# A change to a kernel

A Trainium2 kernel in Tile. Each change is traced through the code before it is run; then its result is given, and at the end why.

## The inputs

From the reference program:

~~~python
kernel_name = 'mk_xattn_seq_d4_seqx_r4_3fb1d8'
~~~

The reference program's inputs, by name, type and shape:

~~~text
x: float32 [16, 100, 512]
ctx_2048: float32 [16, 361, 512]
mask_Bx1xSxS2_ff0: float32 [16, 1, 100, 361]
mask_BxS2_bf1: bool [16, 361]
L0_xattn_Wq: float32 [512, 512]
L0_xattn_bq: float32 [512]
L0_xattn_Wk: float32 [512, 128]
L0_xattn_bk: float32 [128]
L0_xattn_Wv: float32 [512, 128]
L0_xattn_bv: float32 [128]
L0_xattn_Wo: float32 [512, 512]
L0_xattn_bo: float32 [512]
L0_xattn_gamma: float32 [512]
L0_xattn_beta: float32 [512]
L1_xattn_ln1_w: float32 [512]
L1_xattn_ln1_b: float32 [512]
L1_xattn_ln2_w: float32 [512]
L1_xattn_ln2_b: float32 [512]
L1_xattn_maa_x: float32 [512]
L1_xattn_maa_w1: float32 [512, 160]
L1_xattn_maa_w2: float32 [5, 32, 512]
L1_xattn_maa_stack: float32 [1, 5, 512]
L1_xattn_time_decay: float32 [512]
L1_xattn_td_w1: float32 [512, 64]
L1_xattn_td_w2: float32 [64, 512]
L1_xattn_u: float32 [32, 16, 1]
L1_xattn_Wr: float32 [512, 512]
L1_xattn_Wk: float32 [512, 512]
L1_xattn_Wv: float32 [512, 512]
L1_xattn_Wg: float32 [512, 512]
L1_xattn_Wo: float32 [512, 512]
L1_xattn_gn_w: float32 [512]
L1_xattn_gn_b: float32 [512]
L1_xattn_ffn_maa_k: float32 [512]
L1_xattn_ffn_maa_r: float32 [512]
L1_xattn_Wfk: float32 [512, 512]
L1_xattn_Wfr: float32 [512, 512]
L1_xattn_Wfv: float32 [512, 512]
L2_xattn_ln1_w: float32 [512]
L2_xattn_ln1_b: float32 [512]
L2_xattn_q_w: float32 [512, 512]
L2_xattn_q_b: float32 [512]
L2_xattn_k_w: float32 [512, 512]
L2_xattn_k_b: float32 [512]
L2_xattn_v_w: float32 [512, 512]
L2_xattn_v_b: float32 [512]
L2_xattn_cproj_w: float32 [512, 512]
L2_xattn_cproj_b: float32 [512]
L2_xattn_ln2_w: float32 [512]
L2_xattn_ln2_b: float32 [512]
L2_xattn_fc_w: float32 [512, 2048]
L2_xattn_fc_b: float32 [2048]
L2_xattn_proj_w: float32 [2048, 512]
L2_xattn_proj_b: float32 [512]
L3_xattn_ln1_w: float32 [512]
L3_xattn_ln1_b: float32 [512]
L3_xattn_ln2_w: float32 [512]
L3_xattn_ln2_b: float32 [512]
L3_xattn_maa_x: float32 [512]
L3_xattn_maa_w1: float32 [512, 160]
L3_xattn_maa_w2: float32 [5, 32, 512]
L3_xattn_maa_stack: float32 [1, 5, 512]
L3_xattn_time_decay: float32 [512]
L3_xattn_td_w1: float32 [512, 64]
L3_xattn_td_w2: float32 [64, 512]
L3_xattn_u: float32 [32, 16, 1]
L3_xattn_Wr: float32 [512, 512]
L3_xattn_Wk: float32 [512, 512]
L3_xattn_Wv: float32 [512, 512]
L3_xattn_Wg: float32 [512, 512]
L3_xattn_Wo: float32 [512, 512]
L3_xattn_gn_w: float32 [512]
L3_xattn_gn_b: float32 [512]
L3_xattn_ffn_maa_k: float32 [512]
L3_xattn_ffn_maa_r: float32 [512]
L3_xattn_Wfk: float32 [512, 512]
L3_xattn_Wfr: float32 [512, 512]
L3_xattn_Wfv: float32 [512, 512]
~~~

## The kernel

This version passes the check below. Parts that the changes do not touch are left out, as marked.

~~~python
from contextlib import ExitStack
from itertools import cycle
import concourse.bass as bass
import concourse.tile as tile
from concourse import mybir
from concourse.masks import make_identity
from concourse._compat import with_exitstack
F32 = mybir.dt.float32
U8 = mybir.dt.uint8
AF = mybir.ActivationFunctionType
ALU = mybir.AluOpType
AX = mybir.AxisListType
B, L, E, S2 = 16, 100, 512, 361
NC = E // 128
G = 4
NG = B // G
T = G * L
# ... lines 18 to 27 left out
def xattn_sequence(ctx: ExitStack, tc: tile.TileContext, d: dict, out: bass.AP):
# ... lines 29 to 32 left out
    wring = ctx.enter_context(tc.tile_pool(name="wring", bufs=5))
    def psum_bank(es, name, bufs):
        pool = es.enter_context(tc.tile_pool(name=name, bufs=bufs, space=PSUM))
        return lambda n: pool.tile([128, 512], F32, tag="mm", name=n)
# ... lines 37 to 49 left out
    class InOrder:
        def __init__(self, engine):
            self.engine = engine
        def __getattr__(self, name):
            op = getattr(self.engine, name)
            return lambda *args, **kw: tc.keep_in_program_order(op(*args, **kw))
    vector, scalar, gpsimd, sync = map(InOrder, (nc.vector, nc.scalar, nc.gpsimd, nc.sync))
    def mm(**kw):
        pin(nc.tensor.matmul(**kw))
    def turn(out, in_, ident):
        pin(nc.tensor.transpose(out, in_, ident))
    def project_pinned(ps, lhs, rhs, n=NC):
        for c in range(n):
            mm(out=ps, lhsT=lhs(c), rhs=rhs(c), start=(c == 0), stop=(c == n - 1))
    class Filler:
        def __init__(self):
            self.pieces, self.later, self.open, self.closed, self.slot = [], [], None, None, 0
        def add(self, us, slot, fn, then=None, delay=1, chain=None):
            self.pieces.append((us, slot, fn, then, delay, chain))
# ... lines 69 to 85 left out
        def take(self, piece):
# ... lines 87 to 95 left out
            elif then:
# ... lines 97 to 107 left out
        def carry(self, slots):
            self.pieces = [(us, s - slots, *rest) for us, s, *rest in self.pieces]
            self.later = [(s - slots, fn) for s, fn in self.later]
            self.closed = None if self.closed is None else self.closed - slots
# ... lines 112 to 115 left out
    class Slots:
        def __init__(self, banks):
            self.now, self.due, self.turns, self.readers = 0, {}, cycle(banks), {}
        def defer(self, k, fn):
            todo = [fn]
            once = lambda: todo and todo.pop()()
            self.due.setdefault(self.now + k, []).append(once)
            return once
        def begin(self):
            for fn in self.due.pop(self.now, []):
                fn()
        def bank(self):
            t = next(self.turns)
            self.readers.pop(id(t), lambda: None)()
            return t
        def read_later(self, bank, fn):
            once = self.readers[id(bank)] = self.defer(1, fn)
            return once
# ... lines 134 to 152 left out
    def ln_to_channels(pool, g, w, bb, dst, eps, name, bank):
# ... lines 154 to 156 left out
        for i in range(G):
            t = pool.tile([L, E], F32, tag="xn", bufs=G + 1, name=f"xn_{name}_{i}")
            nc.vector.tensor_scalar(
                t, rows[i], mv[:, i, 0:1], rstd[:, i : i + 1], ALU.subtract, ALU.mult
# ... lines 161 to 172 left out
    def layer0(next_weights):
        with ExitStack() as es:
            one = es.enter_context(tc.tile_pool(name="l0_one", bufs=1))
# ... lines 176 to 182 left out
            vec = one.tile([128, 6], F32, name="l0_vec")
            bq, bk, bv = vec[:, 0:4], vec[:, 4:5], vec[:, 5:6]
# ... lines 185 to 187 left out
            kb = one.tile([128, 2], F32, name="l0_kb")
# ... lines 189 to 211 left out
            def chain(fill, us, slot, ps, lhs, rhs, then, n=NC, delay=1):
                bank_of = []
                key = object()
                def step(c):
                    if c == 0:
                        bank_of.append(ps())
                    mm(out=bank_of[0][1], lhsT=lhs(c), rhs=rhs(c), start=(c == 0), stop=(c == n - 1))
# ... lines 219 to 238 left out
            def keys(fill, b, slot=0):
# ... lines 240 to 243 left out
                def then(t):
                    for par in range(2):
                        scalar.activation(
                            live[b]["kz"][:, par, :], t[:, :S2], AF.Identity,
                            bias=kb[:, par : par + 1], scale=par01[:, par : par + 1],
# ... lines 249 to 253 left out
            def values(fill, b, slot=0):
# ... lines 255 to 282 left out
            def maxima(b, x):
# ... lines 284 to 286 left out
                sl = slice(b % G * L, (b % G + 1) * L)
                ss = [score() for r in range(4)]
                for r in BURST:
                    rs = slice(32 * r, 32 * r + 32)
                    mm(
                        out=ss[r][:L, :S2], lhsT=qz[rs, q, sl], rhs=kz[rs, par, :],
# ... lines 293 to 308 left out
            def weights(fill, b, k):
# ... lines 310 to 312 left out
                sl = slice(b % G * L, (b % G + 1) * L)
                pt = t["pt"][k] = two.tile([KW, 4, T], F32, tag="pt", bufs=7, name=f"pt0_{b}_{k}")
                st = [score() for r in range(4)]
                for r in BURST:
                    rs = slice(32 * r, 32 * r + 32)
                    mm(
                        out=st[r][:KW, :T], lhsT=t["kz"][rs, par, k0 : k0 + KW],
                        rhs=qzs[b // G][rs, :, sl], start=True, stop=False,
                    )
                for r in range(4):
                    rs = slice(32 * r, 32 * r + 32)
                    mm(
                        out=st[r][:KW, :T], lhsT=msel[rs, par, :], rhs=t["nx"][rs, :],
                        start=False, stop=True,
                    )
                for r in range(4):
                    vector.tensor_tensor(
                        pt[:, r, :].rearrange("p (q t) -> p q t", t=L),
                        st[r][:KW, :T].rearrange("p (q t) -> p q t", t=L),
                        t["maskT"][:, j, None, :].to_broadcast([KW, 4, L]), ALU.add,
                    )
                def exp():
# ... lines 335 to 338 left out
                    elif j == 2:
# ... lines 340 to 343 left out
            def attend(fill, b, k, slot):
                par, j = k // 3, k % 3
                n = KEYS[j][1]
                def step():
                    if k == 0:
                        live[b]["acc"] = ps_acc.tile([128, 512], F32, tag="acc", name=f"acc_{b}")
                    for r in range(4):
                        rs = slice(32 * r, 32 * r + 32)
                        mm(
                            out=live[b]["acc"][rs, :T], lhsT=vzs[b % 2][:n, j, par, rs],
# ... lines 354 to 356 left out
            def sums(fill, b, par, slot):
                def step(q):
                    for r in range(4):
                        rs = slice(32 * r, 32 * r + 32)
                        mm(
                            out=live[b]["acc"][rs, T : T + L], lhsT=osel[:, 4 * par + q, :],
# ... lines 363 to 375 left out
            def divide(fill, b, slot):
                rb = []
                def step():
                    rb.append(bank(f"rb_{b}"))
                    for q in range(4):
                        mm(
# ... lines 382 to 384 left out
                def then():
                    y = live[b]["y"]
                    vector.tensor_tensor(y, rb[0][:, :T], y, ALU.mult)
                fill.add(1.0, slot, step, then, 1, object())
            def output(fill, b, slot):
# ... lines 390 to 398 left out
                def scaled():
                    v, mv, rstd = st["v"], st["mv"], st["rstd"]
                    vector.tensor_scalar(
                        v, v, mv[:, 0, 0:1], rstd[:, 0:1], ALU.subtract, ALU.mult
                    )
                    gpsimd.tensor_tensor(v, v, rows[:, 1, :], ALU.mult)
                    gpsimd.tensor_tensor(xb[b], v, rows[:, 2, :], ALU.add)
                    del live[b]
# ... lines 407 to 412 left out
            nc.sync.dma_start(out=vec, in_=d["L0_vec"])
# ... lines 414 to 421 left out
            vector.tensor_scalar(bqs, bq, 0.25, None, ALU.mult)
            vector.tensor_scalar(kb, par01, bk, None, ALU.mult)
            m2 = one.tile([128, 2], F32, name="l0_m2")
            vector.tensor_reduce(m2, i32[:, 0:2, :], AX.X, ALU.add)
            vector.tensor_copy(msel, m2[:, :, None].to_broadcast([128, 2, KW]))
            for t in nms + vzs + [osel]:
                gpsimd.memset(t, 0.0)
            for i in range(8):
                gpsimd.memset(osel[:, i, i : i + 1], 1.0)
                vector.tensor_copy(
                    rsel[:, i % 4, :].rearrange("p (r h c) -> p h r c", h=2, c=16)[:, i // 4],
                    i32[:, i, :, None].to_broadcast([128, 4, 16]),
# ... lines 434 to 441 left out
            values(fill, 0)
            keys(fill, 1)
            turn_mask(fill, 1)
            values(fill, 1)
# ... lines 446 to 451 left out
            project_pinned(ps[:L, :], lambda q: bv.to_broadcast([128, L]), lambda q: wo[:, q, :])
            vector.tensor_tensor(rows[:, 0, :], ps[:L, :], rows[:, 0, :], ALU.add)
            ORDER = ["S0", "S1", "T0", "S2", "T1", "S3", "T2", "S4", "T3", "S5", "T4", "S6", "T5", "S7"]
            for b in range(B):
# ... lines 456 to 459 left out
                if bi == 0 and g + 1 < NG:
# ... lines 461 to 469 left out
                if more and prev:
                    values(fill, b + 1, 2)
# ... lines 472 to 480 left out
                if bi < 3 and g + 1 < NG:
                    for q in ((0, 1), (2,), (3,))[bi]:
                        queries(fill, g + 1, q, 4)
                share = fill.total() / len(ORDER)
                due = 0.0
                for slot, (kind, i) in enumerate(ORDER):
                    fill.slot = slot
                    if kind == "T":
                        weights(fill, b, int(i))
                    elif more:
                        maxima(b + 1, int(i))
                    if slot == 0:
                        fill.close()
                        turn_maxima(b)
                    due = fill.run(slot, due + share)
                fill.carry(len(ORDER))
                if b == 1:
                    next_weights()
            attend(fill, B - 1, 5, 0)
            sums(fill, B - 1, 0, 0)
            sums(fill, B - 1, 1, 0)
            divide(fill, B - 1, 1)
            output(fill, B - 1, 2)
            for slot in range(8):
                fill.run(slot, 100.0)
            fill.drain()
    def rwkv_vecs(pool, n):
        t = pool.tile([128, len(RWKV_VECS), NC], F32, tag="vec", name=f"vec_{n}")
        nc.sync.dma_start(out=t, in_=d[f"L{n}_vec"])
        return {k: t[:, i, :] for i, k in enumerate(RWKV_VECS)}
    def rwkv(n, ws, next_weights, last):
        with ExitStack() as es:
            one = es.enter_context(tc.tile_pool(name=f"l{n}a_one", bufs=1))
            two = es.enter_context(tc.tile_pool(name=f"l{n}a_two", bufs=2))
            dram = es.enter_context(
                tc.tile_pool(name=f"l{n}a_dram", bufs=2, space=bass.MemoryType.DRAM)
# ... lines 517 to 523 stand in the diff
            w2a = one.tile([128, E], F32, name="maa_w2a")
            nc.sync.dma_start(out=w2a, in_=d[f"L{n}_maa_w2"][0:128, :])
            w2b = one.tile([96, E], F32, name="td_maa_w2")
            nc.sync.dma_start(out=w2b[:64], in_=d[f"L{n}_td_w2"])
            nc.sync.dma_start(out=w2b[64:], in_=d[f"L{n}_maa_w2"][128:160, :])
            td1 = one.tile([128, NC, 64], F32, name="td_w1")
            nc.sync.dma_start(out=td1, in_=d[f"L{n}_td_w1"].rearrange("(c p) n -> p c n", p=128))
            st01 = one.tile([128, NC, B, 2], F32, name="st01")
            nc.sync.dma_start(out=st01, in_=d["st01"])
            s0 = two.tile([128, NC, B, 16], F32, tag="xm", bufs=3, name="s0")
            nc.sync.dma_start(out=s0, in_=d["s0"])
            for k in ("Wk", "Wv", "Wr", "Wg", "Wo"):
                if k not in ws:
                    ws[k] = load_w(d[f"L{n}_{k}"], f"l{n}_{k}")
            gwb = one.tile([128, 2, NC], F32, name="gwb")
            nc.vector.tensor_scalar(gwb[:, 0, :], vec["gn_w"], 0.5, None, ALU.mult)
            nc.vector.tensor_scalar(gwb[:, 1, :], vec["gn_b"], 0.5, None, ALU.mult)
            eps = one.tile([128, 1], F32, name="eps")
            nc.gpsimd.memset(eps, 1e-5)
            ones = one.tile([128, 128], F32, name="ones")
            nc.vector.tensor_copy(
                ones.rearrange("p (h i) -> p h i", i=16),
                heads8[:, :, None].to_broadcast([128, 8, 16]),
            )
            mean = one.tile([128, 128], F32, name="mean")
            nc.vector.tensor_scalar(mean, ones, 1.0 / 16, None, ALU.mult)
            center = one.tile([128, 128], F32, name="center")
            nc.vector.tensor_tensor(center, ident, mean, ALU.subtract)
            hq = one.tile([128, 2, 4], F32, name="hq")
            nc.vector.tensor_reduce(hq, ident.rearrange("p (h i q) -> p h q i", h=2, q=4), AX.X, ALU.add)
            share = one.tile([128, 2], F32, name="share")
            nc.vector.tensor_reduce(share, hq, AX.X, ALU.add)
            nc.vector.tensor_scalar(share, share, -1.0 / 16, None, ALU.mult)
            gat = one.tile([128, 4, 32], F32, name="gat")
            nc.gpsimd.memset(gat, 0.0)
            for jg in range(4):
                nc.vector.tensor_copy(
                    gat[:, jg, :].rearrange("p (h g q) -> p g h q", g=4, q=4)[:, jg], hq
                )
                nc.vector.tensor_tensor(
                    gat[:, jg, :].rearrange("p (h j) -> p h j", j=16),
                    gat[:, jg, :].rearrange("p (h j) -> p h j", j=16),
                    share[:, :, None].to_broadcast([128, 2, 16]), ALU.add,
                )
# ... lines 568 to 573 stand in the diff
                nc.vector.tensor_copy(fold[:, q, :].rearrange("p (s q) -> p q s", q=4)[:, q], pair)
            for r in range(4):
                rs = slice(32 * r, 32 * r + 32)
                ps = slots.bank()
                for c in range(NC):
                    for q in range(4):
                        mm(
                            out=ps[:, c * 64 : (c + 1) * 64], lhsT=fold[rs, q, :],
                            rhs=s0[rs, c].rearrange("p b (g q) -> p q g b", q=4)[:, q],
                            start=(q == 0), stop=(q == 3),
# ... lines 584 to 589 stand in the diff
            begun = []
            added = {g: [] for g in range(NG)}
            cm = {}
            nws = {}
            def following(u):
                return next(
                    (p for p in pieces if (p[2] is begun[0] if begun else p[1] <= u)), None
                )
            def piece(us, fn, slot=-1000, tag=None):
                pieces.append((us, slot, fn, tag))
            def take(p):
                pieces.remove(p)
                p[2]()
                return p[0]
            def through(tag):
                while any(p[3] == tag for p in pieces):
                    take(following(1 << 20))
            def ln_apply(st, rows, xn, nm):
                def root():
                    ve = two.tile([L, G], F32, tag="ve", name=f"ve_{nm}")
                    rstd = st["rstd"] = two.tile([L, G], F32, tag="rstd", name=f"rstd_{nm}")
                    shift = st["shift"] = two.tile([L, G], F32, tag="shift", name=f"shift_{nm}")
                    gpsimd.tensor_scalar(ve, st["mv"][:, :, 1], 1e-5, None, ALU.add)
                    gpsimd.tensor_tensor(rstd, ve, mhalf[:L, :G], ALU.pow)
                    gpsimd.tensor_tensor(ve, st["mv"][:, :, 0], rstd, ALU.mult)
                    gpsimd.tensor_scalar(shift, ve, -1.0, None, ALU.mult)
                def normed(i):
                    t = stage(f"xn_{nm}_{i}")
                    scalar.activation(
                        t[:L, :], rows[i], AF.Identity, bias=st["shift"][:, i : i + 1],
                        scale=st["rstd"][:, i : i + 1],
                    )
                    xn.append(t)
                return root, normed
            def chain(us, slot, tag, before, ps, lhs, rhs, read):
                bank = []
                def half(i):
                    if i == 0:
                        for fn in before:
                            fn()
                        bank.append(slots.bank())
# ... lines 631 to 633 left out
                    for c in (2 * i, 2 * i + 1):
                        mm(out=ps(bank[0]), lhsT=lhs(c), rhs=rhs(c), start=(c == 0), stop=(c == NC - 1))
# ... lines 636 to 640 left out
            def rows_of(g, t, c):
                if t == "g":
                    return [(slice(0, 128), put[g][t][c].rearrange("r p t -> (r p) t"))]
                rows = put[g][t][1:] if t == "v" else put[g][t]
                rows = rows[c * 128 * T : (c + 1) * 128 * T].rearrange("(p r t) -> r p t", r=4, t=T)
                return [(slice(32 * r, 32 * r + 32), rows[r]) for r in range(4)]
            def projections(g, base):
# ... lines 648 to 675 left out
                def turned(c):
                    tiles()
                    ps = slots.bank()
# ... lines 679 to 682 left out
                    scalar.activation(
                        xa(c), steps(ps[:, :T]), AF.Identity,
                        bias=vec["ln1_b"][:, c : c + 1], scale=vec["ln1_w"][:, c : c + 1],
                    )
                    sx = st["sx"]
                    gpsimd.tensor_tensor(
                        steps(sx[:, c, :]), st["ext"][:, c, :, 0:L], xa(c), ALU.subtract
                    )
                    def mix_x():
                        t = two.tile([128, T], F32, tag="tm", bufs=4, name=f"sm_{nm}_{c}")
                        scalar.mul(t, sx[:, c, :], vec["maa_x"][:, c : c + 1])
                        gpsimd.tensor_tensor(steps(st["xm"][:, c, :]), steps(t), xa(c), ALU.add)
                    soon.append(slots.defer(1, mix_x))
                def inner(lo, hi):
                    p0, z = (0, "z0") if lo == 0 else (64, "tz")
                    rs = slice(p0, p0 + hi - lo)
                    chain(
                        2.7, late, None, soon, lambda ps: ps[rs, :T], lambda c: w1[:, c, lo:hi],
                        lambda c: st["xm"][:, c, :],
                        lambda ps: scalar.activation(st[z][rs, :], ps[rs, :T], AF.Tanh),
                    )
                def mixed(f, c):
                    if c == 0:
                        xj[f] = two.tile([128, NC, T], F32, tag="xm", bufs=3, name=f"xj_{nm}_{f}")
                    ps = slots.bank()
                    cols = slice(c * 128, (c + 1) * 128)
                    rs = slice(32 * f, 32 * f + 32) if f < 4 else slice(64, 96)
                    w, z = (w2a, st["z0"]) if f < 4 else (w2b, st["tz"])
                    mm(out=ps[:, :T], lhsT=w[rs, cols], rhs=z[rs, :], start=True, stop=True)
                    def read():
                        tm = two.tile([128, T], F32, tag="tm", bufs=4, name=f"tm_{nm}_{f}_{c}")
                        vector.scalar_tensor_tensor(
                            tm, ps[:, :T], vec[f"stack{f}"][:, c : c + 1], st["sx"][:, c, :], ALU.add, ALU.mult
                        )
                        gpsimd.tensor_tensor(steps(xj[f][:, c, :]), steps(tm), xa(c), ALU.add)
                    mixes[f].append(slots.read_later(ps, read))
                def linear(f, w, co, read, tag):
                    before = mixes[f] if f >= 0 else soon
                    x = lambda c: xj[f][:, c, :] if f >= 0 else st["xm"][:, c, :]
                    chain(2.7, late, tag, before, lambda ps: ps[:, :T],
                          lambda c: w[:, c, co * 128 : (co + 1) * 128], x, read)
                def plain(f, w, t, co):
                    def read(ps):
                        out = stage(f"{t}_{nm}_{co}")
                        scalar.copy(out[:, :T], ps[:, :T])
                        store(t, co, out[:, :T])
                    linear(f, ws[w], co, read, ("in", g))
                def decay_in():
                    chain(
                        2.7, late, None, mixes[1], lambda ps: ps[:64, :T], lambda c: td1[:, c, :],
                        lambda c: xj[1][:, c, :],
                        lambda ps: scalar.activation(st["tz"][:64, :], ps[:64, :T], AF.Tanh),
                    )
                def decay(co):
                    ps = slots.bank()
                    mm(
                        out=ps[:, :T], lhsT=w2b[:64, co * 128 : (co + 1) * 128], rhs=st["tz"][:64, :],
                        start=True, stop=True,
                    )
                    ew = two.tile([128, T], F32, tag="tm", bufs=4, name=f"ew_{nm}_{co}")
                    scalar.activation(
                        ew, ps[:, :T], AF.Exp, bias=vec["time_decay"][:, co : co + 1], scale=1.0
                    )
                    wd = stage(f"wd_{nm}_{co}")[:, :T]
                    gpsimd.memset(steps(wd)[:, :, 0:1], 0.0)
                    scalar.activation(steps(wd)[:, :, 1:L], steps(ew)[:, :, 0 : L - 1], AF.Exp, scale=-1.0)
                    store("w", co, wd)
                def gate(co):
                    def read(ps):
                        th = two.tile([128, T], F32, tag="tm", bufs=4, name=f"th_{nm}_{co}")
                        scalar.activation(th, ps[:, :T], AF.Tanh, scale=0.5)
                        def product():
                            g2 = stage(f"g2_{nm}_{co}")[:, :T]
                            vector.scalar_tensor_tensor(g2, th, 1.0, ps[:, :T], ALU.add, ALU.mult)
                            store("g", co, g2)
                        slots.read_later(ps, product)
                    linear(4, ws["Wg"], co, read, None)
                for i in range(G):
                    piece(0.0, lambda i=i: stats(i), base - 7 + i)
                piece(0.0, root, base - 3)
                for i in range(G):
# ... lines 764 to 793 left out
            def channels(g, slot):
# ... lines 795 to 804 left out
                def turned(c):
# ... lines 806 to 811 left out
                    ps = slots.bank()
# ... lines 813 to 815 left out
                    scalar.activation(
                        xc, steps(ps[:, :T]), AF.Identity,
                        bias=vec["ln2_b"][:, c : c + 1], scale=vec["ln2_w"][:, c : c + 1],
                    )
                    gpsimd.tensor_tensor(
                        steps(st["sx"][:, c, :]), st["ext"][:, c, :, 0:L], xc, ALU.subtract
                    )
                    def mix():
                        for k, m in (("xk", "ffn_maa_k"), ("xr", "ffn_maa_r")):
                            t = two.tile([128, T], F32, tag="tm", bufs=4, name=f"m{k}_{nm}_{c}")
                            scalar.mul(t, st["sx"][:, c, :], vec[m][:, c : c + 1])
                            gpsimd.tensor_tensor(steps(st[k][:, c, :]), steps(t), xc, ALU.add)
                    soon.append(slots.defer(1, mix))
                def keys(co):
# ... lines 830 to 835 left out
                    chain(
                        2.7, slot, None, soon, lambda ps: ps[:, :T],
                        lambda c: cm["Wfk"][:, c, co * 128 : (co + 1) * 128], lambda c: st["xk"][:, c, :], read,
                    )
                def gates_of(i):
# ... lines 841 to 843 left out
                    chain(
                        3.45, slot, None, [], lambda ps: ps[:L, :],
                        lambda c: st["xr"][:, c, i * L : (i + 1) * L], lambda c: cm["Wfr"][:, c, :], read,
                    )
                def values(i):
                    b = g * G + i
                    def read(ps):
                        def add():
                            th = st[i]
                            vector.scalar_tensor_tensor(th, th, 1.0, ps[:L, :], ALU.add, ALU.mult)
                            vector.scalar_tensor_tensor(xb[b], th, 0.5, xb[b], ALU.mult, ALU.add)
                            if last:
                                sync.dma_start(out=out[b], in_=xb[b])
                        slots.read_later(ps, add)
                    chain(
                        3.45, slot, None, [], lambda ps: ps[:L, :],
                        lambda c: st["kk"][:, c, i * L : (i + 1) * L], lambda c: cm["Wfv"][:, c, :], read,
                    )
                def written(fn):
                    rest, pieces[:] = pieces[:], []
                    fn()
                    got, pieces[:] = pieces[:], rest
                    return got
                some = lambda fn, n: written(lambda: [piece(0.01, lambda i=i: fn(i), slot) for i in range(n)])
                root, normed = ln_apply(st, [xb[g * G + i] for i in range(G)], xn, nm)
                return {
                    "stats": some(stats, G) + written(lambda: piece(0.01, root, slot)),
                    "normed": some(normed, G),
                    "turned": written(lambda: [piece(0.45, lambda c=c: turned(c), slot) for c in range(NC)]),
                    "first": written(lambda: [keys(co) for co in range(NC)] + [gates_of(0), values(0)]),
                    "second": written(lambda: [gates_of(1), values(1), gates_of(2), gates_of(3)]),
                    "third": written(lambda: values(2)),
                    "fourth": written(lambda: values(3)),
                }
            def channel_stream(groups, slot):
                got = []
                parts = [channels(g, slot) for g in groups]
                for k in ("stats", "normed", "turned"):
                    got += parts[0][k]
                for p, q in zip(parts, parts[1:] + [{"stats": [], "normed": [], "turned": []}]):
                    got += p["first"] + q["stats"] + p["second"] + q["normed"]
# ... lines 885 to 905 stand in the diff
                        out=rep[t], in_=bass.AP(x.tensor, n0, [[4 * T, 32], [0, 4], [1, 2 * T]])
                    )
            def bonus(C, part):
# ... lines 909 to 916 stand in the diff
                    t["bonus"] = slots.read_later(
                        ps, lambda: vector.tensor_tensor(t["rk"], ps[:, :T], t["v"], ALU.mult)
                    )
                else:
                    t["bonus"]()
                    for r in range(4):
# ... lines 923 to 933 stand in the diff
                    sync.dma_start(
                        out=a[64 * h : 64 * h + 64],
                        in_=bass.AP(v.tensor, n0, [[0, 16], [4 * T, 4], [1, 2 * T]]),
                    )
            def first(u):
# ... lines 939 to 971 stand in the diff
                t, c = chunks[C], C % NC
                og = t["og"] = two.tile([128, T], F32, tag="og", bufs=1, name=f"og_{n}_{C}")
                sq = two.tile([128, T], F32, tag="sq", bufs=1, name=f"sq_{n}_{C}")
                scalar.copy(og, acc[:, :T])
                scalar.activation(sq, acc[:, :T], AF.Square)
                def variance():
                    ps = slots.bank()
                    mm(out=ps[:, :T], lhsT=mean, rhs=sq, start=True, stop=True)
                    scalar.activation(sq, ps[:, :T], AF.Ln, bias=eps, scale=1.0)
                    scalar.activation(sq, sq, AF.Exp, scale=-0.5)
                def scaled():
                    scalar.activation(
                        og, og, AF.Identity, bias=gwb[:, 1, c : c + 1], scale=gwb[:, 0, c : c + 1]
                    )
                parts = (
                    variance, lambda: gpsimd.tensor_tensor(og, og, sq, ALU.mult), scaled,
                    lambda: gpsimd.tensor_tensor(t["g"], t["g"], og, ALU.mult),
                )
                t["norm"] = [slots.defer(2 + i, fn) for i, fn in enumerate(parts)]
            def gates(C):
                g, c = C // NC, C % NC
                if c == 0 and g:
                    through(("wo", g - 1))
                chunks[C]["g"] = two.tile([128, T], F32, tag="gc", bufs=5, name=f"gc_{n}_{C}")
                sync.dma_start(out=chunks[C]["g"], in_=rows_of(g, "g", c)[0][1])
            def output(g, slot):
                rest, pieces[:] = pieces[:], []
                before = [lambda: [fn() for c in range(NC) for fn in chunks[NC * g + c]["norm"]]]
                for i in range(G):
                    x = xb[g * G + i]
                    def read(ps, x=x):
                        added[g].append(
                            slots.read_later(ps, lambda: vector.tensor_tensor(x, ps[:L, :], x, ALU.add))
                        )
                    chain(
                        3.45, slot, ("wo", g), before, lambda ps: ps[:L, :],
                        lambda c, i=i: chunks[NC * g + c]["g"][:, i * L : (i + 1) * L],
                        lambda c: ws["Wo"][:, c, :], read,
                    )
                pieces.extend(rest)
            UNITS = 32 * NG
            u, due = -42, 0.0
            while u < UNITS + 6 or pieces or slots.due:
                slots.now = u
                g = (u + 10) // 32
                if u % 32 == 22 and g + 1 < NG:
                    projections(g + 1, u + 7)
                elif u % 32 == 22 and g + 1 == NG:
                    pieces.extend(channel_stream(range(NG - 1), u + 7))
                elif u % 32 == 0 and u > 0:
                    if u == UNITS:
                        for i in range(len(pieces) - 4, len(pieces)):
                            pieces[i] = (pieces[i][0], u + 8, *pieces[i][2:])
                        rest = channel_stream([NG - 1], u + 8)
                        pieces[len(pieces) - 4 : len(pieces) - 4] = rest[: G + 1]
                        pieces.extend(rest[G + 1 :])
                    output(g - 1, u + 7)
                for k, at_u in (("Wfk", UNITS - 46), ("Wfr", UNITS - 40), ("Wfv", UNITS - 35)):
                    if 0 <= u - at_u < NC:
                        load_part(cm, n, k, u - at_u)
                if u >= UNITS and not nws and not any(p[3] == ("wo", NG - 1) for p in pieces):
                    nws.update(next_weights())
                unit = 0 <= u < UNITS
                if 0 <= u + 2 < UNITS:
# ... lines 1036 to 1046 stand in the diff
                        enter(C)
                    elif at == 5:
                        repeat(C, 0, "w")
# ... lines 1050 to 1069 stand in the diff
                    p = following(u)
                    if p is None:
                        break
                    due -= take(p)
                u += 1
            return nws
    def l2_vecs(pool):
        t = pool.tile([128, len(L2_VECS), NC], F32, tag="vec2", name="vec2")
        nc.sync.dma_start(out=t, in_=d["L2_vec"])
        return {k: t[:, i, :] for i, k in enumerate(L2_VECS)}
    def layer2_attention(ws, next_weights):
        with ExitStack() as es:
            one = es.enter_context(tc.tile_pool(name="l2a_one", bufs=1))
            two = es.enter_context(tc.tile_pool(name="l2a_two", bufs=2))
            score = psum_ring(es, "l2a_sc", 4)
            ps_acc = es.enter_context(tc.tile_pool(name="l2a_acc", bufs=1, space=PSUM))
            ps_misc = es.enter_context(tc.tile_pool(name="l2a_misc", bufs=1, space=PSUM))
            misc = lambda name: ps_misc.tile([128, 512], F32, tag="m", name=name)
            bank = psum_bank(es, "l2a_mm", 2)
            vec = l2_vecs(one)
            row = one.tile([L, E], F32, name="l2_cb")
            nc.sync.dma_start(out=row, in_=d["L2_cproj_b"].partition_broadcast(L))
            m8r = one.tile([B, S2], U8, name="m8r")
            nc.sync.dma_start(out=m8r, in_=d["mask1"])
            mfr = one.tile([B, S2], F32, name="mfr")
            m8T = one.tile([KW, 3, B], F32, name="m8T")
            scale = 1.0 / 32.0 ** 0.5
            ones = one.tile([128, KW], F32, name="l2_ones")
            nc.gpsimd.memset(ones, 1.0)
            nms = []
            for i in range(2):
                nm = one.tile([L, NC, 128], F32, name=f"nm2_{i}")
                nc.gpsimd.memset(nm, 0.0)
# ... lines 1103 to 1113 left out
            def normed(g):
# ... lines 1115 to 1117 left out
                for i in range(G):
                    t = two.tile([L, E], F32, tag="xn", bufs=G, name=f"xn_l2a_{g}_{i}")
                    nc.vector.tensor_scalar(
                        t, rows[i], mv[:, i, 0:1], rstd[:, i : i + 1], ALU.subtract, ALU.mult
# ... lines 1122 to 1124 left out
            def turn_rows(g, c):
# ... lines 1126 to 1131 left out
                nc.scalar.activation(
                    yT[:, c, :], ps[:, :T], AF.Identity,
                    bias=vec["ln1_b"][:, c : c + 1], scale=vec["ln1_w"][:, c : c + 1],
                )
            def queries(g, co):
# ... lines 1137 to 1143 left out
                nc.vector.tensor_scalar(
                    qTs[g][:, co, :], ps[:, :T], vec["q_b"][:, co : co + 1], scale, ALU.add, ALU.mult
                )
            def masks(b):
                t = live[b]
                m8 = t["m8"]
                some = t["some"] = two.tile([128, 2], F32, tag="some", name=f"some_{b}")
                nc.vector.tensor_reduce(some[:, 0:1], m8, AX.X, ALU.max)
                nc.vector.tensor_scalar(some[:, 1:2], some[:, 0:1], FLT_MAX, None, ALU.mult)
                t["mask"] = two.tile([L, S2], F32, tag="mask", name=f"mask2_{b}")
                nc.vector.tensor_scalar(
                    t["mask"], m8[:L], 1.0, some[:L, 1:2], ALU.subtract, ALU.mult
                )
                t["kmask"] = two.tile([KW, 3], F32, tag="kmask", bufs=3, name=f"kmask_{b}")
                nc.vector.tensor_scalar(
                    t["kmask"], m8T[:, :, b], 1.0, some[:KW, 1:2], ALU.subtract, ALU.mult
                )
                t["kbias"] = two.tile([128, NC], F32, tag="kbias", name=f"kbias_{b}")
                nc.vector.tensor_scalar(t["kbias"], vec["k_b"], some[:, 0:1], None, ALU.mult)
# ... lines 1163 to 1176 left out
            def values(b, j):
# ... lines 1178 to 1184 left out
            def maxima(b, c):
                t, qT = live[b], qTs[b // G]
                sl = slice(b % G * L, (b % G + 1) * L)
                ss = [score() for r in range(4)]
                for r in BURST:
                    rs = slice(32 * r, 32 * r + 32)
                    mm(
                        out=ss[r][:L, :S2], lhsT=qT[rs, c, sl], rhs=t["kT"][rs, c, :],
# ... lines 1193 to 1207 left out
            def weights(b, j):
                t, qT = live[b], qTs[b // G]
                k0 = KEYS[j][0]
                sl = slice(b % G * L, (b % G + 1) * L)
                st = [score() for r in range(4)]
                for r in BURST:
                    rs = slice(32 * r, 32 * r + 32)
                    mm(out=st[r][:KW, :T], lhsT=ones[rs, :], rhs=t["nx"][rs, :], start=True, stop=False)
                for c in range(NC):
                    for r in range(4):
                        rs = slice(32 * r, 32 * r + 32)
                        mm(
                            out=st[r][:KW, c * L : (c + 1) * L], lhsT=t["kT"][rs, c, k0 : k0 + KW],
                            rhs=qT[rs, c, sl], start=False, stop=(c == NC - 1),
# ... lines 1222 to 1231 left out
                elif j == 2:
                    n = KEYS[2][1]
                    nc.gpsimd.tensor_tensor(t["pa"][:n], t["pa"][:n], pt[:n], ALU.add)
            def attend(b):
                t = live[b]
                acc = t["acc"] = ps_acc.tile([128, 512], F32, tag="acc", name=f"av2_{b}")
                for c in range(NC):
                    for j, (_, n) in enumerate(KEYS):
                        for r in range(4):
                            h0 = 32 * r
                            mm(
# ... lines 1243 to 1247 left out
            def divide(b):
                t = live[b]
                sm = misc(f"sum2_{b}")
                for r in range(4):
                    mm(
# ... lines 1253 to 1257 left out
                nc.vector.tensor_tensor(y, t["acc"][:, :T], y, ALU.mult)
            def output(b):
# ... lines 1260 to 1265 left out
                del live[b]
# ... lines 1267 to 1277 left out
            for j in range(3):
                values(0, j)
# ... lines 1280 to 1288 left out
            project_pinned(
                ps[:L, :], lambda c: vec["v_b"][:, c : c + 1].to_broadcast([128, L]),
# ... lines 1291 to 1293 left out
            for b in range(B):
# ... lines 1295 to 1298 left out
                if b % G == 1 and g + 1 < NG:
# ... lines 1300 to 1302 left out
                if more:
                    values(b + 1, 0)
# ... lines 1305 to 1309 left out
                if more:
                    values(b + 1, 1)
                    maxima(b + 1, 0)
                    values(b + 1, 2)
# ... lines 1314 to 1329 left out
                if b % G == 1 and g + 1 < NG:
                    for c in range(NC):
                        turn_rows(g + 1, c)
                if b % G == 2 and g + 1 < NG:
# ... lines 1334 to 1341 left out
    def layer2_ffn(fc, next_weights):
        with ExitStack() as es:
            one = es.enter_context(tc.tile_pool(name="l2b_one", bufs=1))
# ... lines 1345 to 1352 left out
            vec = l2_vecs(one)
# ... lines 1354 to 1357 left out
            for g in range(NG):
                yT = two.tile([128, NC, T], F32, tag="yT", name=f"yTb_{g}")
                ln_to_channels(
                    two, g, vec["ln2_w"], vec["ln2_b"],
# ... lines 1362 to 1394 left out
                t = two.tile([128, 128], F32, tag="pr", name=f"pr_{g}")
# ... lines 1396 to 1407 left out
    def load_part(ws, layer, k, c):
        if c == 0:
            ws[k] = wring.tile([128, NC, 512], F32, tag="w", name=f"l{layer}_{k}")
        sync.dma_start(out=ws[k][:, c, :], in_=d[f"L{layer}_{k}"][c * 128 : (c + 1) * 128, :])
# ... lines 1412 to 1420 left out
def kernel(**inputs):
# ... lines 1422 to 1426 left out
    def chunks(v):
# ... lines 1428 to 1443 left out
    a["L0_vec"] = np.concatenate([bq, chunks(get(p + "bk")), chunks(get(p + "bv"))], axis=1)
    a["L0_rows"] = np.stack([get(p + "bo"), get(p + "gamma"), get(p + "beta")])
    for n in (1, 3):
        p = f"L{n}_xattn_"
        for k in ("Wr", "Wk", "Wv", "Wg", "Wo", "Wfk", "Wfr", "Wfv"):
# ... lines 1449 to 1453 left out
        a[f"L{n}_vec"] = np.stack(
            [
                chunks(stack[0, int(k[5:])] if k.startswith("stack") else get(p + k).reshape(E))
# ... lines 1457 to 1463 left out
    a["L2_vec"] = np.stack([chunks(get(p + k)) for k in L2_VECS], axis=1)
    a["L2_fc_b"] = chunks(get(p + "fc_b"))
# ... lines 1466 to 1476 left out
~~~

## The check

Each version is built for the chip and then run in the instruction-level simulator with its race detector on. The run must end, and the outputs must be finite and agree with the reference within bounds. A version can fail by a data race, a semaphore race, a deadlock, NaN or inf, wrong values, a read of memory that it has not written, or a refusal by the build. The simulator fills memory that was never written with NaN and refuses most reads of bytes that still belong to an earlier tile. Tile gives a tile its slot at its first write; tiles of one tag take their slots in the order in which the code first writes them, while other ready work may be reordered; a deadlock over slots is found when the kernel is built.

## Change 1, to the kernel above

~~~diff
--- before.py
+++ after.py
@@ -517,7 +517,9 @@
             )
             psum = es.enter_context(tc.tile_pool(name=f"l{n}a_ps", bufs=1, space=PSUM))
             acc = psum.tile([128, 512], F32, name="acc")
-            slots = Slots([psum.tile([128, 512], F32, name=f"mm{i}") for i in range(7)])
+            slots = Slots([psum.tile([128, 512], F32, name=f"mm{i}") for i in range(3)])
+            kbs = [psum.tile([128, 512], F32, name=f"kb{i}") for i in range(3)]
+            pr = psum.tile([128, 512], F32, name="pr")
             vec = rwkv_vecs(one, n)
             w1 = one.tile([128, NC, 160], F32, name="maa_w1")
             nc.sync.dma_start(out=w1, in_=d[f"L{n}_maa_w1"].rearrange("(c p) n -> p c n", p=128))
@@ -568,6 +570,10 @@
             s0r = one.tile([128, 4, NC, 4, B], F32, name="s0r")
             pair = one.tile([128, 32], F32, name="pair")
             nc.vector.tensor_reduce(pair, ident.rearrange("p (r s) -> p s r", s=32), AX.X, ALU.add)
+            rep4 = one.tile([128, 128], F32, name="rep4")
+            nc.vector.tensor_copy(
+                rep4.rearrange("p (s q) -> p s q", q=4), pair[:, :, None].to_broadcast([128, 32, 4])
+            )
             fold = two.tile([128, 4, 128], F32, tag="stage", bufs=6, name="fold")
             nc.gpsimd.memset(fold, 0.0)
             for q in range(4):
@@ -584,6 +590,8 @@
                         )
                 scalar.copy(s0r[:, r].rearrange("p c g b -> p (c g b)"), ps[:, : NC * 64])
             steps = lambda t: t.rearrange("p (b t) -> p b t", t=L)
+            for kb in kbs:
+                vector.memset(steps(kb[:, :T])[:, :, 0], 1.0)
             stage = lambda name: two.tile([128, 512], F32, tag="stage", bufs=6, name=name)
             put = {}
             pieces = []
@@ -885,21 +893,20 @@
                     got += p["third"] + q["turned"] + p["fourth"]
                 return got
             chunks = {}
-            products = {}
+            values, products = {}, {}
             def enter(C):
                 g, c = C // NC, C % NC
                 through(("in", g))
                 t = chunks[C] = {"rep": {}}
-                for k, bufs in (("v", 2), ("k", 1), ("r", 1)):
+                for k, bufs in (("v", 1), ("k", 2), ("r", 1)):
                     t[k] = two.tile([128, T], F32, tag=f"{k}c", bufs=bufs, name=f"{k}c_{n}_{C}")
                     for ps, rows in rows_of(g, k, c):
                         sync.dma_start(out=t[k][ps], in_=rows)
-                repeat(C, 0, "k")
             def repeat(C, rp, names):
                 g, c = C // NC, C % NC
                 rep = chunks[C]["rep"].setdefault(rp, {})
                 for t in names:
-                    rep[t] = two.tile([128, 2, T], F32, tag=f"{t}rep", bufs=3, name=f"{t}r_{n}_{C}_{rp}")
+                    rep[t] = two.tile([128, 2, T], F32, tag=f"{t}rep", bufs=2, name=f"{t}r_{n}_{C}_{rp}")
                     x = put[g][t]
                     n0 = x.offset + (c * 128 + 2 * rp) * T
                     sync.dma_start(
@@ -909,8 +916,8 @@
                 t, c = chunks[C], C % NC
                 if part == 0:
                     t["rk"] = two.tile([128, T], F32, tag="rk", bufs=1, name=f"rk_{n}_{C}")
-                    scalar.mul(t["k"], t["k"], vec["u"][:, c : c + 1])
-                    gpsimd.tensor_tensor(t["rk"], t["r"], t["k"], ALU.mult)
+                    scalar.mul(t["rk"], t["k"], vec["u"][:, c : c + 1])
+                    gpsimd.tensor_tensor(t["rk"], t["r"], t["rk"], ALU.mult)
                 elif part == 1:
                     ps = slots.bank()
                     mm(out=ps[:, :T], lhsT=ones, rhs=t["rk"], start=True, stop=True)
@@ -923,11 +930,11 @@
                         rs = slice(32 * r, 32 * r + 32)
                         mm(out=acc[rs, :T], lhsT=center[:, rs], rhs=t["rk"], start=True, stop=False)
             def where(u):
-                return u // 8, u % 8 // 2, u % 2
+                return u // 8, u % 4, u % 8 // 4
             def fetch(u):
                 C, jg, rp = where(u)
                 g, c = C // NC, C % NC
-                a = products[u] = two.tile([128, 2, T], F32, tag="a", bufs=6, name=f"a_{n}_{u}")
+                a = values[u] = two.tile([128, 2, T], F32, tag="vr", bufs=3, name=f"vr_{n}_{u}")
                 v = put[g]["v"]
                 for h in range(2):
                     n0 = v.offset + (c * 128 + 64 * h + 16 * jg + 2 * rp) * T
@@ -939,33 +946,33 @@
                 C, jg, rp = where(u)
                 g = C // NC
                 scalar.copy(
-                    products[u].rearrange("p r (b t) -> p r b t", t=L)[:, :, :, 0],
+                    values[u].rearrange("p r (b t) -> p r b t", t=L)[:, :, :, 0],
                     s0r[:, 2 * rp : 2 * rp + 2, C % NC, jg, g * G : (g + 1) * G],
                 )
-            def product(u):
-                C, jg, rp = where(u)
-                p4 = products[u].rearrange("p r (b t) -> p r b t", t=L)
-                vector.tensor_tensor(
-                    p4[:, :, :, 1:L], p4[:, :, :, 1:L],
-                    chunks[C]["rep"][rp]["k"].rearrange("p r (b t) -> p r b t", t=L)[:, :, :, 0 : L - 1],
-                    ALU.mult,
-                )
-            def scan(u):
+            def keys_of(C, r):
+                rs = slice(32 * r, 32 * r + 32)
+                mm(
+                    out=steps(kbs[(4 * C + r) % 3][:, :T])[:, :, 1:L], lhsT=rep4[rs, :],
+                    rhs=steps(chunks[C]["k"][rs, :])[:, :, 0 : L - 1], start=True, stop=True,
+                )
+            def recurrence(u):
                 C, jg, rp = where(u)
                 rep = chunks[C]["rep"][rp]
-                a = products[u]
+                a = products[u] = two.tile([128, 2, T], F32, tag="a", bufs=8, name=f"a_{n}_{u}")
                 for i in range(2):
-                    vector.tensor_tensor_scan(a[:, i, :], rep["w"][:, i, :], a[:, i, :], 0.0, ALU.mult, ALU.add)
+                    kb = kbs[(4 * C + 2 * rp + i) % 3]
+                    vector.tensor_tensor(pr[:, :T], values[u][:, i, :], kb[:, :T], ALU.mult)
+                    vector.tensor_tensor_scan(a[:, i, :], rep["w"][:, i, :], pr[:, :T], 0.0, ALU.mult, ALU.add)
                 gpsimd.tensor_tensor(a, a, rep["r"], ALU.mult)
-            def gather(p):
-                C, jg = p // 4, p % 4
+                del values[u]
+            def gather(u):
+                C, jg, rp = where(u)
                 for r in range(4):
                     mm(
                         out=acc[32 * r : 32 * r + 32, :T], lhsT=gat[:, jg, :],
-                        rhs=products[2 * p + r // 2][:, r % 2, :], start=False, stop=(jg == 3),
-                    )
-                for u in (2 * p, 2 * p + 1):
-                    del products[u]
+                        rhs=products[u - 4 + r // 2 * 4][:, r % 2, :], start=False, stop=(jg == 3),
+                    )
+                del products[u - 4], products[u]
                 if jg == 3:
                     norm(C)
             def norm(C):
@@ -1036,11 +1043,14 @@
                     fetch(u + 2)
                 if 0 <= u + 1 < UNITS:
                     first(u + 1)
-                if unit:
-                    product(u)
                 slots.begin()
                 if unit:
-                    scan(u)
+                    recurrence(u)
+                C, at = u // 8, u % 8
+                if unit and at == 3:
+                    keys_of(C, 3)
+                elif at == 7 and 0 <= C + 1 < NC * NG:
+                    keys_of(C + 1, 1)
                 C, at = u // 8 + 1, u % 8
                 if 0 <= C < NC * NG:
                     if at == 4:
@@ -1050,20 +1060,22 @@
                     elif at == 6:
                         repeat(C, 0, "r")
                         bonus(C, 0)
+                        keys_of(C, 0)
                     elif at == 7:
-                        repeat(C, 1, "kw")
                         bonus(C, 1)
                 C = u // 8
-                if 0 <= C < NC * NG and at == 0:
-                    repeat(C, 1, "r")
+                if unit and at == 0:
+                    keys_of(C, 2)
+                elif unit and at in (1, 2):
+                    repeat(C, 1, " wr"[at])
                 if 0 <= C < NC * NG and at == 2:
                     bonus(C, 2)
                 if 0 < C <= NC * NG and at == 4:
                     gates(C - 1)
-                if u % 2 and 0 <= (u - 3) // 2 < UNITS // 2:
-                    gather((u - 3) // 2)
+                if 0 <= u - 2 < UNITS and (u - 2) % 8 >= 4:
+                    gather(u - 2)
                 due = min(due, 0.0) + (2.5 if 0 <= u < 29 else 2.95 if u < UNITS - 32 else 3.9)
-                due -= 0.45 * (u % 2) + 0.7 * (at in (2, 7)) if unit else 0.0
+                due -= 0.8 * (at in (6, 7, 0, 1)) + 0.7 * (at in (2, 7)) + 0.4 * (at in (0, 3, 6, 7)) if unit else 0.0
                 for p in [p for p in pieces if p[0] == 0 and p[1] <= u]:
                     take(p)
                 while due > 0:
~~~

### Trace

1. The hunks, in order.
- PSUM: `slots` falls from 7 banks to 3; three `kb` banks and one `pr` bank are added.
- `rep4` [128,128] is added in pool `one`.
- A VectorE memset sets column 0 of each sequence in each `kb` to 1.0.
- `enter`: tag `vc` goes 2→1 and `kc` 1→2; the DRAM repeat of `k` goes. `wrep`/`rrep` go 3→2.
- `bonus` part 0 scales into `rk` and leaves `t["k"]` alone.
- `where` is remapped: `jg = u % 4`, `rp = u % 8 // 4`.
- `fetch`/`first` use `values` (tag `vr`, 3 slots).
- `product`/`scan` become `keys_of` and `recurrence` (`a` has 8 slots). `gather` takes a unit number.
- The main loop is rescheduled, and the `due` costs change.

2. PSUM space. `acc` 1 + `mm` 3 + `kb` 3 + `pr` 1 = 8 banks, each [128,512] fp32 = 2 KiB. It was 1+7 = 8, so the full memory is met exactly.

3. SBUF growth per partition, with [128,2,400] = 3200 B. `krep` −9600, `wrep` −3200, `rrep` −3200, `vr` +9600, `a` +6400, `vc`/`kc` −1600+1600, `rep4` +512. Net: +512 B. The total cannot be formed from the printed lines.

4. Does `rep4` pick the right rows? `pair[p,s]` is 1 where p%32 = s, so `rep4[p,m]` is 1 where p%32 = m//4. `keys_of(C,r)` contracts partitions 32r..32r+31, giving out[m] = k[32r + m//4]. `rows_of` puts DRAM row 4p+r at partition 32r+p, so this is DRAM row 4(m//4)+r. The old repeat, `[[4 * T, 32], [0, 4], [1, 2 * T]]` from row 2rp, gave partition m row 4(m//4)+2rp+i. With r = 2rp+i they agree.

5. The time shift. The output is columns 1..99 of each sequence and `rhs` is columns 0..98: [128,4,99] against [32,4,99], 396 columns in one bank. Column 0 of `values` is the state copied by `first`, multiplied by the 1.0 in `kb`. The old code left column 0 unmultiplied, so the product is the same.

6. Does `start=True` in `keys_of` destroy the 1.0 columns? The Trainium skill's PSUM page says `first_mm` clears bits and not data, and unwritten bytes stay readable by VectorE. VectorE writes ignore the bits, and no accumulating matmul lands on those columns. The 1.0 survives all later matmuls, and every byte of `kb[:, :T]` is written before its first read.

7. Rotation of `kb`: bank (4C+r)%3.
- C=0: r=0 is written at u=−2 (bank 0), r=1 at u=−1 (bank 1), both before `recurrence(0)`.
- r=2 is written at u=0 into bank 2; r=3 at u=3 into bank 0, after `recurrence(3)`, the last reader of r=0. Units 4–7 read banks 2 and 0.
- C=1: r=0 at u=6 into 4%3 = 1, whose last reader was unit 3. r=1 at u=7 into 5%3 = 2, after `recurrence(7)`. r=2 at u=8 into 6%3 = 0, last read at unit 7. r=3 at u=11 into bank 1, after unit 11 read it as r=0.
- Last: at u=127, C+1 = 16 fails `< NC * NG`; C=15 has r=3 at u=123.
In each case the write follows the last read in code order, so Tile's dependency orders it. Consecutive row tiles in one bank are separated by that VectorE read.

8. `chunks[C]["k"]`: loaded by `enter(C)` at at=4, first read at at=6, last at at=3 of its own chunk. `bonus` no longer overwrites it: `scalar.mul(t["rk"], t["k"], ...)`. With `vc` at 1, `v` is read by the bonus reader by the `slots.begin()` of at=0, or by `t["bonus"]()` at at=2, before the next `enter` at at=4.

9. `repeat` slots. (C,0) `w`/`r` are written at at=5/6 into the slots of (C−1,0), last read at unit 3. (C,1) are written at at=1/2 (`" wr"[1]` = "w", `[2]` = "r") into those of (C−1,1), last read at unit 7. They are needed at unit 4. No tile waits for a later reader.

10. `vr`: `fetch(u+2)` precedes `recurrence(u)`; live tiles are u, u+1, u+2, and u−1 had its last read in the previous trip. Three suffice.

11. `a` and `gather`. At u=6 tiles 0..6 are live, 7 of 8; `gather(4)` then drops 0 and 4. At u=7 `gather(5)` drops 1 and 5; u=8 drops 2, 6; u=9 drops 3, 7. Tile 8 needs one old slot, and tile 0's is already released. `products[u - 4 + r // 2 * 4]` has the same `jg` and rp = r//2. At the end `gather(127)` runs at u=129, within `UNITS + 6`.

12. `acc`. `bonus(C, 2)` starts it at u=8C+2; gathers run at 8C+6..8C+9 with jg 0..3, and `norm(C)` at 8C+9. The next start is at 8C+10. `norm` ran at 8C+9 before too, so `gates(C)` at 8C+12 still precedes its use of `t["g"]` at 8C+14.

13. Can three `slots` banks lose an open chain? A chain takes its bank in `half(0)`. `following` returns only that chain's pieces while `begun` is set, as its test `p[2] is begun[0]` shows. Other bank calls come from `variance` (u%8 = 3) and `bonus` part 1 (at=7), four units apart. Overwriting needs three calls between halves. The poorest unit inside the run, at=7, still gains 2.5−1.9 = 0.6, its neighbours 1.3 or more, so a half of about 1.35 to 1.7 is repaid in about two units. Zero-cost pieces such as `stats` and `root` are not seen taking banks.

14. Late readers with three banks: `bank()` runs the registered reader before handing out the bank, so the `mixed`, `product`, `add` and bonus reads come before reuse. A `read` that itself registers a reader would escape if it were deferred. Lines 636 to 640, where `read` is called, are left out; each printed `read` that registers a reader does its own deferring. No failure is shown there. The setup loop's fourth trip reuses bank 0 after the immediate `scalar.copy` of trip 0.

15. Operand legality. `tensor_tensor(pr, values, kb)` has one PSUM input and an fp32 PSUM output, legal by the Trainium skill's limit of one PSUM tensor input for VectorE. The scan likewise has only `pr` in PSUM. GpSimd sees only `a` and `rep["r"]`, both SBUF. `pr` is rewritten for i=1 after the i=0 scan on the same engine, and Tile tracks both the read-after-write and the reuse.

16. Names. `channels` has its own local `values` function, so the new dict does not replace it; `fetch`, `first` and `recurrence` see the dict. `steps` is defined just above the memset loop. `at` is set before its first new use. No printed call to the removed `scan`, outer `product` or pair-index `gather` remains.

17. Waiting cycles. Each pinned instruction waits only on work earlier in code order: `keys_of` on `enter`'s DMA and an earlier recurrence, `gather` on a GpSimd product two or more units old, `fetch` on a finished recurrence. No cycle forms.

18. Weighing. The riskiest access is the `kb` read with its preserved 1.0 column; the bits-not-data rule and the rotation in step 7 close it. What remains is the unseen chain lines with fewer banks, and 512 B of unknown headroom. The forecast is a pass.

Verdict before the run: it passes the check (chance of passing: 87 in 100).

### Result

The version deadlocked.

~~~text
DeadlockException: Deadlock detected!
Tile l1_Wfr_8450 (needed by I-8451, InstDMACopy from kernel.py::55) is waiting for a slot of tag 'w' of pool 'wring' (bufs=5); all of that tag's slots are held by l1_Wfk_8247, l1_Wg_5327, l1_Wo_5329, l1_Wr_926, l1_Wv_924.
If the tiles on a line above must be live at the same time, raise bufs= for their tag or give some of them another tag.
  line 1485, in kernel: with tile.TileContext(nc) as tc:
~~~

## Trying a fix

Tag 'w' has five slots. `l1_Wfk` took the released one, and `l1_Wr`, `l1_Wv`, `l1_Wg` and `l1_Wo` keep the rest. `l1_Wfr` is first written at u = `UNITS - 40` = 88. The last `("in", 3)` chains are guaranteed only by `through` in `enter(12)`, at u = 92. The new `due` line charges 6.2 per eight units instead of 3.2, so Wr and Wv chains now come after 88. The pinned load precedes matmuls that it needs finished; a later sync instruction likely closes the circle. The repair here places the load behind that guarantee. `load_part` precedes `enter` within a trip, so 93 is the first safe unit, where `Wfv` already starts. A sixth slot would cost 8192 B per partition, of unknown headroom.

~~~diff
--- before.py
+++ after.py
@@ -1034,5 +1034,5 @@
                         pieces.extend(rest[G + 1 :])
                     output(g - 1, u + 7)
-                for k, at_u in (("Wfk", UNITS - 46), ("Wfr", UNITS - 40), ("Wfv", UNITS - 35)):
+                for k, at_u in (("Wfk", UNITS - 46), ("Wfr", UNITS - 35), ("Wfv", UNITS - 35)):
                     if 0 <= u - at_u < NC:
                         load_part(cm, n, k, u - at_u)
~~~

By u = 93 every Wk, Wv and Wr chain is in the code, so Wfr and Wfv both find a slot. The four Wfr parts arrive by u = 96. Its first use, `gates_of(0)`, stands behind the slot limit of 93, four turned pieces and four key chains, about 12.6 of budget, so near u = 98 at the earliest. Layer 3 runs the same loop. What remains is a second fault over slots or stale data hidden by this one. Chance of passing: 76 in 100.

The patched version passed the check.

The run confirms that starting `Wfr` at u = 93 removes the deadlock and that no other failure in the check was hidden behind it; the patched version was not run on a chip. The patch cures the fault and gives up five units of early loading for `Wfr`. `Wfk` at `UNITS - 46`, u = 82, still precedes the forced drain at 92, so its slot rests on the budget alone and is another place to check when the budget changes. The lines that queue the `linear` pieces, 764 to 793, are left out, so the order of the Wr and Wv chains around u = 88 and u = 92 is inferred from the message, the printed `through` and this run. Neither the message nor the run names the later instruction that closes the circle.

## Why change 1 failed

The rule is that a slot comes free only after every access to its holder. A load pinned in the in-order `sync` stream that is written before its victim's last reader makes that stream wait for the reader. The build deadlocks if that reader needs, directly or through other queues, a later `sync` instruction, such as a load of `fetch`. Writing the load after the last reader avoids this. Before the change only the larger budget protected these lines: at 2.95 a unit, 32 units netted 81.6, against 69.6 after it.

On a chip. The build stops while the instructions are being ordered, so no program exists and nothing reaches a chip.

The trace in hindsight. Step 17 went wrong: "Each pinned instruction waits only on work earlier in code order", and so did its conclusion, "No cycle forms". It listed `keys_of`, `gather` and `fetch`, and assumed that the unchanged `load_part` calls stayed safe. No step visited `wring`, and step 18 left it out of its list of what remains. Step 13 read the new `due` charges only to judge whether a chain's bank survives, never asking which fixed-unit events depend on pieces having been drained.

The size of the squeeze could be estimated from printed costs. If `linear` is called for each of four weights and `NC` columns, that is 43.2; with `inner` twice (5.4), `decay_in` (2.7) and four `output` chains (13.8) it makes 65.1. Only 4.5 of 69.6 is left for `mixed`, `turned` and `decay`, against 16.5 before. The rotations of `kb`, `a` and `vr` recount correctly, and the patched version passed with them unchanged.

To carry over. When a change alters a budget that paces deferred work, list the loads still issued at fixed loop indices, and check that the last reader of each ring slot they reuse is still written before them, or at least that it needs nothing later from the queue that issues the load.
